# A change to a kernel

A Trainium2 kernel in raw Bass. Each change is traced through the code before it is run; then its result is given, and at the end why.

## The inputs

From the reference program:

~~~python
kernel_name = 'mk_flamingo_gated_d1_seqx_r8_543a25'
~~~

The reference program's inputs, by name, type and shape:

~~~text
x: float32 [128, 64, 128]
ctx_1024: float32 [128, 64, 128]
mask_BxSxS2_bk1: bool [128, 64, 64]
g_xattn: float32 [1]
g_ffn: float32 [1]
L0_xattn_Wq: float32 [128, 128]
L0_xattn_bq: float32 [128]
L0_xattn_Wk: float32 [128, 128]
L0_xattn_bk: float32 [128]
L0_xattn_Wv: float32 [128, 128]
L0_xattn_bv: float32 [128]
L0_ffn_gate_w: float32 [8, 128]
L0_ffn_w1: float32 [8, 128, 128]
L0_ffn_w2: float32 [8, 128, 128]
L0_ffn_w3: float32 [8, 128, 128]
L0_ffn_sw1: float32 [128, 128]
L0_ffn_sw2: float32 [128, 128]
L0_ffn_sw3: float32 [128, 128]
L0_ffn_expert_bias: float32 [8]
~~~

## The kernel

This version passes the check below. Parts that the changes do not touch are left out, as marked.

~~~python
from contextlib import ExitStack
import numpy as np
import concourse.bass as bass
from concourse import mybir
F32 = mybir.dt.float32
F32R = mybir.dt.float32r
U8 = mybir.dt.uint8
U32 = mybir.dt.uint32
I32 = mybir.dt.int32
ALU = mybir.AluOpType
ACT = mybir.ActivationFunctionType
X = mybir.AxisListType.X
P = 128
BATCHES, SEQ, DIM = 128, 64, 128
EXPERTS, TOP_K = 8, 2
TOKENS = BATCHES * SEQ
TILE = P
TILES = 4
GROUP = TILES * TILE
GROUPS = TOKENS // GROUP
ALL_TILES = GROUPS * TILES
PAIR = TILE // SEQ
EPS = 1e-5
SCALE = float(np.float32(1.0) / np.sqrt(np.float32(DIM)))
MASKED = -1e9
FAR = -3e38
PAIRS = EXPERTS * (EXPERTS - 1) // 2
REGION = TOKENS
RECORD = 264
X_AT, S_AT, Q_AT, ID_AT = DIM, 2 * DIM, 2 * DIM + 2, 2 * DIM + 4
SLOTS = 6
HALF = TILE // 2
FULL = TOKENS // TILE - PAIRS // 2
SORTED = FULL + PAIRS
EXPERTS_OF = [(a, b) for a in range(EXPERTS) for b in range(a + 1, EXPERTS)]
QUADS = -(-SORTED // 4)
EARLY_GROUPS = 11
EARLY = (EARLY_GROUPS * GROUP - PAIRS * (TILE - 1)) // TILE // 4 * 4
PARTS = ((0, EARLY), (EARLY, SORTED))
TABLE_OPS = (0, 12, 12 + 27)
ROWS_KNOWN = (10, 12 + 23)
LISTED = 12 + 25
FACTS_MADE = 13
NOWHERE = TOKENS
ROUND, ROUND_HALF = float(3 * 2 ** 22 * TILE), float(3 * 2 ** 22 * HALF)
WCOLS = 3 * DIM
GATE_ROWS = 32
SHARED_COLS = 3 * DIM + GATE_ROWS
STEPS = GROUPS + 6
AHEAD = [(), (2, 3), (4, 5), (6, 7), (8, 9, 10), (11, 12, 13), (14, 15)]
ON_POOL = 9
ACT_NORMS = {1: (2,), 2: (3,), 3: (4,), 4: (5, 6), 5: (7, 8)}
POOL_NORMS = {4: (9,), 5: (10, 11), 6: (12, 13), 7: (14, 15)}
ROUTES = [(0, 1)] + [(g, g + 2) for g in range(1, GROUPS - 1, 2)] + [(GROUPS - 1, GROUPS)]
LAST = len(ROUTES) - 1
RANKED = {hi + 5: b for b, (lo, hi) in enumerate(ROUTES) if b < LAST}
SECOND, WEIGHED, PLACED = ({s + k: b for s, b in RANKED.items()} for k in (1, 1, 2))
SIZES = (TILES, 2 * TILES)
MOST = 2 * TILES
EARLY_ROUTES = [hi for lo, hi in ROUTES].index(EARLY_GROUPS) + 1
COUNT_STEP = EARLY_GROUPS + 7
ROUTE_OPS, COUNTED = 25, 21
def tiles_of_batch(b):
    lo, hi = ROUTES[b]
    return range(TILES * lo, TILES * hi)
def scatter_plan():
    plan, ready = {}, []
    for s in range(STEPS):
        n = 4 if s < GROUPS + 4 else len(ready)
        a, ready = ready[:n], ready[n:]
        if s in PLACED:
            ready += [(PLACED[s], t) for t in tiles_of_batch(PLACED[s])]
        m = 0 if s < GROUPS + 2 else len(ready)
        plan[s], ready = (a, ready[:m]), ready[m:]
    return plan, ready + [(b, t) for b, (lo, hi) in enumerate(ROUTES) if hi + 7 >= STEPS for t in tiles_of_batch(b)]
SCATTERS, LAST_SCATTERS = scatter_plan()
def in_quad(q):
    return min(4, SORTED - 4 * q)
def slot_count(q):
    return sum(in_quad(k) for k in range(q % SLOTS, q + 1, SLOTS))
def come_count(q):
    return sum(1 if i < FULL else 2 for k in range(q % SLOTS, q + 1, SLOTS) for i in range(4 * k, 4 * k + in_quad(k)))
def build(nc, x, ctx_t, mask, w_qk, w_v, b_qk, bv_row, bias_row, gates, w_exp, w_sh, out):
    stack = ExitStack()
    with stack:
        def sb(name, shape, dt=F32):
            return stack.enter_context(nc.sbuf_tensor(name, shape, dt))
        def sem(name):
            return stack.enter_context(nc.semaphore(name))
        def ring(name, n, shape, dt=F32):
            whole = sb(name, [P, n] + shape, dt)
            return [whole[:, i] for i in range(n)]
        scratch = nc.dram_tensor("scratch", (PAIRS * REGION + TILE, RECORD), F32, kind="Internal").ap()
        heads = scratch[:PAIRS * REGION].rearrange("(c r) k -> r c k", c=PAIRS)
        rec = sb("rec", [P, ALL_TILES, RECORD])
        nT2 = ring("nT2", 2, [GROUP])
        w = sb("w", [P, EXPERTS, WCOLS])
        wsh = sb("wsh", [P, SHARED_COLS])
        wsh2 = sb("wsh2", [P, DIM])
        wqk, wv = sb("wqk", [P, 2 * DIM]), sb("wv", [P, DIM])
        wq_sum, wq_shift, wq_c = sb("wq_sum", [P, 1]), sb("wq_shift", [P, 2]), sb("wq_c", [P, DIM])
        mT, u_col = sb("mT", [P, DIM]), sb("u_col", [P, 1])
        bqk, bv, bv_hi, bv_parts = sb("bqk", [P, 2]), sb("bv", [2, DIM]), sb("bv_hi", [2, DIM], F32R), sb("bv_parts", [2, DIM], F32R)
        bias_all = sb("bias_all", [P, EXPERTS])
        gate_in, gate_t = sb("gate_in", [P, 2]), sb("gate_t", [P, 2])
        ident, ones = sb("ident", [P, P]), sb("ones", [P, P])
        minus = sb("minus", [P, P])
        ones_r, minus_r = sb("ones_r", [P, P], F32R), sb("minus_r", [P, P], F32R)
        restart = {n: sb(f"restart{n}", [P, PAIRS * n]) for n in SIZES}
        neg_half = sb("neg_half", [P, 3 * TILES])
        counts_i, counts_f = sb("counts_i", [P, 80], I32), sb("counts_f", [P, 80])
        desc, cat_id, cat_low, rank_of, steps_of, in_upper = (counts_f[:, 0:8], counts_f[:, 8:36], counts_f[:, 36:64],
                                                             counts_f[:, 64:65], counts_f[:, 65:71], counts_f[:, 72:73])
        first_of = sb("first_of", [P, 6])
        nowhere = sb("nowhere", [P, 4], U32)
        blank = sb("blank", [P, RECORD])
        masked = sb("masked", [P, TILES, SEQ])
        mask_sb = sb("mask_sb", [P, ALL_TILES, SEQ], U8)
        ctx_in = ring("ctx_in", 4, [GROUP])
        stats1, stats2, moments1, moments2 = (sb(n, [P, ALL_TILES, k]) for n, k in (("stats1", 6), ("stats2", 6), ("moments1", 2), ("moments2", 2)))
        var1, var2, rstd1, rstd2, nbias1, nbias2 = (sb(n, [P, ALL_TILES]) for n in ("var1", "var2", "rstd1", "rstd2", "nbias1", "nbias2"))
        nT = ring("nT", 2, [GROUP])
        kT, vals = ring("kT", 2, [GROUP]), ring("vals", 3, [TILES, DIM])
        probs, weighted, turned = ring("probs", 2, [TILES, SEQ]), ring("weighted", 2, [TILES, SEQ]), ring("turned", 2, [TILES // 2, TILE])
        neg_max, row_sum, row_inv = ring("neg_max", 2, [TILES]), ring("row_sum", 2, [TILES]), ring("row_inv", 2, [TILES])
        sig = sb("sig", [P, ALL_TILES, EXPERTS])
        gates_T = sb("gates_T", [P, TILE])
        ranked, hot = sb("ranked", [P, MOST, EXPERTS]), sb("hot", [P, MOST, EXPERTS])
        top, w1st, w2nd = sb("top", [P, MOST]), sb("w1st", [P, MOST]), sb("w2nd", [P, MOST])
        w_pair, hots = sb("w_pair", [P, MOST, 2]), sb("hots", [P, MOST, 2, EXPERTS])
        cat = sb("cat", [P, MOST])
        cat_hot, so_far = ring("cat_hot", 2, [PAIRS * MOST], F32R), ring("so_far", 2, [PAIRS * MOST], F32R)
        taken = sb("taken", [P, PAIRS * MOST])
        place = sb("place", [P, MOST])
        running = sb("running", [P, PAIRS], F32R)
        spot = sb("spot", [P, ALL_TILES], U32)
        first_le, facts = sb("first_le", [P, PAIRS, 6]), sb("facts", [P, 5, 2 * PAIRS])
        whole, halves, left, reach, early_tiles, taken_of, lower, covered = (
# ... lines 139 to 150 left out
        two_banks = stack.enter_context(nc.psum_tensor("two_banks", [P, 2 * GROUP], F32))
        at_bank, side_bank = two_banks[:, :GROUP], two_banks[:, GROUP:]
        banks = [stack.enter_context(nc.psum_tensor(f"bank{i}", [P, GROUP], F32)) for i in range(6)]
# ... lines 154 to 196 left out
        def sync(sp):
            def load_x(g):
                sp.dma_start(row_of(g), x_tiles[:, TILES * g:TILES * (g + 1), :]).then_inc(x_in[g], 16)
            def load_ctx(g):
                if g >= 4:
                    sp.wait_ge(k_done, g - 3)
                    sp.wait_ge(v_done, g - 3)
                sp.dma_start(ctx_in[g % 4], ctx_t[:, g * GROUP:(g + 1) * GROUP]).then_inc(ctx_come[g % 4], 16)
            regs, last_regs = ([sp.alloc_register(f"{n}{j}") for j in range(4)] for n in ("row", "last"))
            def gather(q):
# ... lines 207 to 211 left out
                if mixed:
                    sp.load(last_regs[:len(mixed)], last_tab[0:1, mixed[0] - FULL:hi - FULL])
                at = [sp.snap(r, min_val=0, max_val=PAIRS * REGION) for r in regs[:hi - lo]]
                last_at = [sp.snap(r, min_val=0, max_val=PAIRS * REGION) for r in last_regs[:len(mixed)]]
                for i in range(lo, min(hi, FULL)):
                    sp.dma_start(got[q % SLOTS][:, i % 4, :], scratch[bass.ds(at[i - lo], TILE), :]).then_inc(got_in[q % SLOTS], 16)
# ... lines 218 to 220 left out
            def load_mask(k, lo, hi):
                sp.dma_start(mask_sb[:, lo:hi, :], mask[:, lo:hi, :]).then_inc(mask_in[k], 16)
# ... lines 223 to 244 left out
            for g in range(9, GROUPS):
                load_ctx(g)
                if g == 10:
                    sp.dma_start(w[:, :, :], w_exp).then_inc(w_in, 16)
            for k, (lo, hi) in enumerate(PARTS):
                sp.wait_ge(table_made, (TABLE_OPS[1], LISTED)[k])
                sp.wait_ge(recs_stored[k], 16 * TILES * (EARLY_GROUPS, GROUPS - EARLY_GROUPS)[k])
# ... lines 252 to 255 left out
        def tensor(pe):
            def attend(g):
# ... lines 258 to 261 left out
                if g >= 3:
                    pe.wait_ge(sh_out_made, g - 2)
                if g + 3 in PLACED:
                    pe.wait_ge(route_made, ROUTE_OPS * PLACED[g + 3] + COUNTED + 1)
                for j in range(TILES // 2):
                    for t, b in ((0, 0), (1, 1), (0, 1), (1, 0)):
# ... lines 268 to 271 left out
            def turn_normed(g):
                pe.wait_ge(*((first_made, TILES * (g + 1)) if g < ON_POOL else (ahead_made, TILES * (g + 1 - ON_POOL))))
                if g:
                    pe.wait_ge(nT_made, g)
# ... lines 276 to 289 left out
            def project_k(g):
                pe.wait_ge(ctx_come[g % 4], 16 * (g // 4 + 1))
                if g:
                    pe.wait_ge(k_made, g)
                else:
                    pe.wait_ge(fold_made, 2)
                if g >= 5:
                    pe.wait_ge(sh_act_made, g - 4)
                pe.matmul(k_bank[:, :], mT[:, :], ctx_in[g % 4], start=True, stop=True).then_inc(k_done, 1)
            def project_v(g):
                if g:
                    pe.wait_ge(v_made, g)
                else:
                    pe.wait_ge(v_in, 16)
                    pe.wait_ge(cast_made, 4)
# ... lines 305 to 332 left out
            def turn_gates(g):
                pe.wait_ge(gates_made, g + 1)
                pe.transpose(back_ps, gates_T[:, :], ident[:, :]).then_inc(back_done, 1)
            def find_places(b):
                n = len(tiles_of_batch(b))
                by_cat = lambda ap: ap[:, :n * PAIRS].rearrange("p (c t) -> p c t", t=n)
                at = by_cat(side_bank)
                pe.wait_ge(route_made, ROUTE_OPS * b + COUNTED)
                pe.wait_ge(rows_made, min(ROUTES[b][1] + 4, GROUPS))
                if b == 0:
                    pe.wait_ge(cast_made, 2)
                done = pe.matmul(at, minus_r[:, :], by_cat(cat_hot[b % 2]), start=True, stop=False)
                done = pe.matmul(at, ones_r[:, :], by_cat(so_far[b % 2]), start=False, stop=(b == 0))
                if b:
                    done = pe.matmul(at, ones_r[:, :], running[:, :].unsqueeze(2).to_broadcast([P, PAIRS, n]), start=False, stop=True)
                done.then_inc(pos_done, 1)
            def count_records(k):
                pe.wait_ge(route_made, ROUTE_OPS * (EARLY_ROUTES, len(ROUTES))[k])
                if k == 0:
                    pe.wait_ge(nT_made, GROUPS)
                pe.matmul(count_banks[k][:, 0:PAIRS], ones[:, :], running[:, :].bitcast(F32), start=True, stop=True).then_inc(counts_done, 1)
            def lay_table(k):
                n = PARTS[k][1] - PARTS[k][0]
                pe.wait_ge(table_made, ROWS_KNOWN[k])
                for j, column in enumerate((t_row[:, :], mine[:, 2:3], mine[:, 3:4])):
                    done = pe.matmul(count_banks[k][0:1, 64 + j * n:64 + (j + 1) * n], column, ident[:, :n], start=True, stop=True)
                done.then_inc(tabs_done, 1)
# ... lines 360 to 365 left out
            def shared_gate(g):
                pe.wait_ge(v_made, min(g + 5, GROUPS))
                if g:
                    pe.wait_ge(sh_T_made, g)
                pe.matmul(gate_banks[0][:, :], wsh[:, DIM:2 * DIM], nT2[g % 2], start=True, stop=True).then_inc(sh_gate_done, 1)
            def shared_down(g):
                pe.wait_ge(sh_T_made, g + 1)
                pe.wait_ge(rows_made, min(g + 3, GROUPS))
                if g:
                    pe.wait_ge(sh_out_made, g)
                else:
                    pe.wait_ge(wsh2_made, 1)
                for t in range(TILES):
# ... lines 379 to 392 left out
            def turn_sorted(i):
                q = i // 4
                if i % 4 == 0:
                    pe.wait_ge(got_in[q % SLOTS], 16 * come_count(q))
                pe.wait_ge(*(gT_made, i) if i else (sig_made, GROUPS))
                pe.transpose(gT_bank[:, :TILE], got[q % SLOTS][:, i % 4, :DIM], ident[:, :]).then_inc(gT_done, 1)
            def layer1(i):
                pe.wait_ge(gT_made, i + 1)
                pe.wait_ge(*(act_made, 2 * (i - 1)) if i >= 2 else ((sh_act_made, GROUPS), (exp_made, TILES * GROUPS))[i])
                for e in range(2):
                    for rows, w1 in parts_of(i, e, 0):
                        done = pe.matmul(up_banks[i % 2][rows, tile_at(e)], gT[i % 3][:, rows], w1, start=True, stop=True)
                    done.then_inc(up_done, 1)
                pe.wait_ge(*(hid_made, 2 * (i - 1)) if i >= 2 else ((sh_T_made, GROUPS), (turned_made, GROUPS))[i])
                for e in range(2):
                    for rows, w3 in parts_of(i, e, DIM):
                        done = pe.matmul(gate_banks[i % 2][rows, tile_at(e)], gT[i % 3][:, rows], w3, start=True, stop=True)
                    done.then_inc(gate_done, 1)
            def turn_hidden(i):
                pe.wait_ge(hid_made, 2 * (i + 1))
                if i:
                    pe.wait_ge(hT_made, i)
                for e in range(2):
                    done = pe.transpose(hT_bank[:, tile_at(e)], hid[i % 3][:, e, :], ident[:, :])
                done.then_inc(hT_done, 1)
            def layer2(i):
                pe.wait_ge(hT_made, i + 1)
                pe.wait_ge(*(y_made, i) if i else (sh_out_made, GROUPS))
                for e in range(2):
                    for rows, w2 in parts_of(i, e, 2 * DIM):
                        done = pe.matmul(y_bank[rows, :DIM], hT[i % 3][:, e, rows], w2, start=(e == 0), stop=(e == 1))
                done.then_inc(y_done, 1)
            pe.wait_ge(wq_made, 4)
            pe.wait_ge(bqk_in, 16)
            pe.matmul(at_bank[:, 0:DIM], wqk[:, DIM:], wq_c[:, :], start=True, stop=True)
            pe.matmul(at_bank[:, DIM:DIM + 1], wq_c[:, :], bqk[:, 1:2], start=True, stop=True).then_inc(fold_done, 1)
            pe.wait_ge(ident_made, 2)
            for s in range(STEPS):
                if 4 <= s < GROUPS + 4:
                    attend(s - 4)
                if 2 <= s < GROUPS + 2:
                    make_scores(s - 2)
                if 3 <= s < GROUPS + 3:
                    turn_probs(s - 3)
                if 6 <= s:
                    turn_gates(s - 6)
                if 1 <= s <= GROUPS:
                    turn_normed(s - 1)
                if 1 <= s <= GROUPS:
                    project_k(s - 1)
                if s in PLACED:
                    find_places(PLACED[s])
                if 5 <= s < GROUPS + 5:
                    turn_again(s - 5)
                if 1 <= s <= GROUPS:
                    project_v(s - 1)
                if 6 <= s:
                    shared_down(s - 6)
                if 5 <= s < GROUPS + 5:
                    shared_up(s - 5)
                    make_gates(s - 5)
                    shared_gate(s - 5)
                if s == COUNT_STEP:
                    count_records(0)
                if s == COUNT_STEP + 1:
                    lay_table(0)
            pe.wait_ge(table_made, TABLE_OPS[1])
            pe.wait_ge(w_in, 16)
            turn_sorted(0)
            turn_sorted(1)
            for i in range(SORTED + 2):
                if i == EARLY:
                    pe.wait_ge(table_made, LISTED)
                if i < SORTED:
                    if i % 2 == 0:
                        load_experts(i)
                    layer1(i)
                if i + 2 < SORTED:
                    turn_sorted(i + 2)
                if 1 <= i <= SORTED:
                    turn_hidden(i - 1)
                if i >= 2:
                    layer2(i - 2)
                if i == 0:
                    find_places(LAST - 1)
                if i == 5:
                    find_places(LAST)
                if i == 7:
                    count_records(1)
                if i == 11:
                    lay_table(1)
        def scalar(ac):
            def norm_first(g):
                ac.wait_ge(nbias1_made, g + 1)
                for t in range(TILES * g, TILES * (g + 1)):
                    ac.activation(rec[:, t, :DIM], rec[:, t, X_AT:X_AT + DIM], ACT.Identity, bias=nbias1[:, t:t + 1],
                                  scale=rstd1[:, t:t + 1]).then_inc(first_made, 1)
            def norm_again(g):
                ac.wait_ge(nbias2_made, g + 1)
                ac.wait_ge(nT_done, g + 1)
                for t in range(TILES * g, TILES * (g + 1)):
                    ac.activation(rec[:, t, :DIM], rec[:, t, X_AT:X_AT + DIM], ACT.Identity, bias=nbias2[:, t:t + 1],
                                  scale=rstd2[:, t:t + 1]).then_inc(rec_made, 1)
            def copy_sorted(i):
                ac.wait_ge(gT_done, i + 1)
                if i >= 3:
                    ac.wait_ge(gate_done, 2 * (i - 2))
                ac.activation(gT[i % 3], gT_bank[:, :TILE], ACT.Copy).then_inc(gT_made, 1)
            ac.dma_start(bqk[:, :], b_qk).then_inc(bqk_in, 16)
            ac.dma_start(gate_in[:, :], gates.to_broadcast([P, 2])).then_inc(gates_in, 16)
            ac.dma_start(bv[:, :], bv_row.to_broadcast([2, DIM])).then_inc(bv_in, 16)
            ac.dma_start(bias_all[:, :], bias_row.to_broadcast([P, EXPERTS])).then_inc(bias_in, 16)
            ac.wait_ge(gates_in, 16)
            ac.activation(gate_t[:, :], gate_in[:, :], ACT.Tanh).then_inc(tanh_g, 1)
            norm_first(0)
            ac.wait_ge(fold_done, 1)
            ac.activation(mT[:, :], at_bank[:, 0:DIM], ACT.Copy, scale=SCALE).then_inc(fold_made, 1)
            ac.activation(u_col[:, :], at_bank[:, DIM:DIM + 1], ACT.Copy, scale=SCALE).then_inc(fold_made, 1)
            ac.wait_ge(fold_made, 2)
            ac.wait_ge(ones_made, 1)
            norm_first(1)
            for s in range(1, STEPS):
                if 5 <= s < GROUPS + 5:
                    norm_again(s - 5)
                if 6 <= s:
                    g = s - 6
                    ac.wait_ge(back_done, g + 1)
                    ac.activation(sig[:, TILES * g:TILES * (g + 1), :],
                                  back_ps.rearrange("p (t r) -> p t r", t=TILES)[:, :, :EXPERTS], ACT.Copy, bias=0.5, scale=0.5).then_inc(sig_made, 1)
                if 1 <= s <= GROUPS:
                    g = s - 1
                    ac.wait_ge(nT_done, g + 1)
                    if g >= 2:
                        ac.wait_ge(scores_done, g - 1)
                    ac.activation(nT[g % 2], nT_bank[:, :], ACT.Identity, bias=ones[:, 0:1]).then_inc(nT_made, 1)
                if 2 <= s < GROUPS + 2:
                    g = s - 2
                    ac.wait_ge(max_made, g + 1)
                    if g >= 2:
                        ac.wait_ge(weighted_made, g - 1)
                        ac.wait_ge(inv_made, g - 1)
                    for t in range(TILES):
                        ac.activation(probs[g % 2][:, t, :], s_bank[:, t * SEQ:(t + 1) * SEQ], ACT.Exp, bias=neg_max[g % 2][:, t:t + 1],
                                      accum_out=row_sum[g % 2][:, t:t + 1]).then_inc(exp_made, 1)
                if 1 <= s <= GROUPS:
                    g = s - 1
                    ac.wait_ge(k_done, g + 1)
                    ac.activation(kT[g % 2], k_bank[:, :], ACT.Identity, bias=u_col[:, 0:1]).then_inc(k_made, 1)
                if 5 <= s < GROUPS + 5:
                    g = s - 5
                    ac.wait_ge(nT2_done, g + 1)
                    if g >= 2:
                        ac.wait_ge(sh_gate_done, g - 1)
                    ac.activation(nT2[g % 2], n2_bank[:, :], ACT.Copy).then_inc(nT2_made, 1)
                if 1 <= s <= GROUPS:
                    g = s - 1
                    ac.wait_ge(v_done, g + 1)
                    if g >= 3:
                        ac.wait_ge(attn_done, g - 2)
                    else:
                        ac.wait_ge(tanh_g, 1)
                    ac.activation(vals[g % 3], by_tile(v_bank), ACT.Copy, scale=gate_t[:, 0:1]).then_inc(v_made, 1)
# ... lines 555 to 588 left out
        def vector(dve):
            def stats_first(groups):
                for g in groups:
                    dve.wait_ge(x_in[g], 16)
                    for t in range(TILES * g, TILES * (g + 1)):
                        dve.bn_stats(stats1[:, t, :], rec[:, t, X_AT:X_AT + DIM]).then_inc(stats1_made, 1)
                for g in groups:
                    dve.wait_ge(stats1_made, TILES * (g + 1))
                    for t in range(TILES * g, TILES * (g + 1)):
                        dve.bn_aggr(moments1[:, t, :], stats1[:, t, :]).then_inc(moments1_made, 1)
            def stats_again(g):
                dve.wait_ge(rows_made, g + 1)
                for t in range(TILES * g, TILES * (g + 1)):
                    dve.bn_stats(stats2[:, t, :], rec[:, t, X_AT:X_AT + DIM]).then_inc(stats2_made, 1)
                dve.wait_ge(stats2_made, TILES * (g + 1))
                for t in range(TILES * g, TILES * (g + 1)):
                    dve.bn_aggr(moments2[:, t, :], stats2[:, t, :]).then_inc(moments2_made, 1)
            def invert_sums(g):
                dve.wait_ge(exp_made, TILES * (g + 1))
                if g >= 2:
                    dve.wait_ge(weighted_made, g - 1)
                dve.reciprocal(row_inv[g % 2], row_sum[g % 2]).then_inc(inv_made, 1)
            def mask_scores(g):
# ... lines 612 to 619 left out
                dve.tensor_reduce(neg_max[g % 2], at, X, ALU.max, negate=True).then_inc(max_made, 1)
            def rank_first(b):
                tiles, past = tiles_of_batch(b), ROUTE_OPS * b
                n = len(tiles)
                full = [P, n, EXPERTS]
                r_, h_, top_ = ranked[:, :n, :], hot[:, :n, :], top[:, :n]
                down = desc.unsqueeze(1).to_broadcast(full)
                dve.wait_ge(sig_made, ROUTES[b][1])
                dve.wait_ge(bias_in, 16)
                dve.wait_ge(count_made, 1)
                dve.tensor_tensor(r_, sig[:, tiles[0]:tiles[0] + n, :], bias_all[:, :].unsqueeze(1).to_broadcast(full), ALU.add).then_inc(route_made, 1)
                dve.wait_ge(route_made, past + 1)
                dve.reduce_max(top_, r_, X).then_inc(route_made, 1)
                dve.wait_ge(route_made, past + 2)
                dve.tensor_tensor(h_, r_, top_.unsqueeze(2).to_broadcast(full), ALU.is_equal).then_inc(route_made, 1)
                dve.wait_ge(route_made, past + 3)
                dve.tensor_tensor(h_, h_, down, ALU.mult).then_inc(route_made, 1)
                dve.wait_ge(route_made, past + 4)
                dve.reduce_max(w1st[:, :n], h_, X).then_inc(route_made, 1)
                dve.wait_ge(route_made, past + 5)
                dve.tensor_tensor(h_, down, w1st[:, :n].unsqueeze(2).to_broadcast(full), ALU.is_equal).then_inc(route_made, 1)
            def rank_second(b):
                n, past = len(tiles_of_batch(b)), ROUTE_OPS * b
                full = [P, n, EXPERTS]
                r_, h_, top_ = ranked[:, :n, :], hot[:, :n, :], top[:, :n]
                down = desc.unsqueeze(1).to_broadcast(full)
                dve.wait_ge(route_made, past + 6)
                dve.scalar_tensor_tensor(r_, h_, FAR, r_, ALU.mult, ALU.add).then_inc(route_made, 1)
                dve.wait_ge(route_made, past + 7)
                dve.reduce_max(top_, r_, X).then_inc(route_made, 1)
                dve.wait_ge(route_made, past + 8)
                dve.tensor_tensor(h_, r_, top_.unsqueeze(2).to_broadcast(full), ALU.is_equal).then_inc(route_made, 1)
                dve.wait_ge(route_made, past + 9)
                dve.tensor_tensor(h_, h_, down, ALU.mult).then_inc(route_made, 1)
                dve.wait_ge(route_made, past + 10)
                dve.reduce_max(w2nd[:, :n], h_, X).then_inc(route_made, 1)
            def weigh_pair(b):
                n, past = len(tiles_of_batch(b)), ROUTE_OPS * b
                full = [P, n, 2, EXPERTS]
                tiles = slice(tiles_of_batch(b)[0], tiles_of_batch(b)[0] + n)
                pair, h_, cat_ = w_pair[:, :n, :], hots[:, :n], cat[:, :n]
                dve.wait_ge(route_made, past + 11)
                dve.tensor_tensor(pair[:, :, 0], w1st[:, :n], w2nd[:, :n], ALU.max).then_inc(route_made, 1)
                dve.tensor_tensor(pair[:, :, 1], w1st[:, :n], w2nd[:, :n], ALU.min).then_inc(route_made, 1)
                dve.wait_ge(route_made, past + 13)
                dve.tensor_tensor(h_, desc.unsqueeze(1).unsqueeze(1).to_broadcast(full),
                                  pair.unsqueeze(3).to_broadcast(full), ALU.is_equal).then_inc(route_made, 1)
                dve.scalar_tensor_tensor(cat_, pair[:, :, 0], -3.0, pair[:, :, 0], ALU.add, ALU.mult).then_inc(route_made, 1)
                dve.wait_ge(route_made, past + 15)
                dve.tensor_tensor(h_, h_, sig[:, tiles, :].unsqueeze(2).to_broadcast(full), ALU.mult).then_inc(route_made, 1)
                dve.scalar_tensor_tensor(cat_, cat_, -0.5, pair[:, :, 1], ALU.mult, ALU.subtract).then_inc(route_made, 1)
                dve.wait_ge(route_made, past + 16)
                dve.reduce_sum(rec[:, tiles, S_AT:S_AT + 2], h_, X).then_inc(route_made, 1)
                dve.wait_ge(route_made, past + 18)
                dve.scalar_tensor_tensor(rec[:, tiles, Q_AT:Q_AT + 2], rec[:, tiles, S_AT:S_AT + 2], gate_t[:, 1:2],
                                         rec[:, tiles, S_AT:S_AT + 2], ALU.mult, ALU.mult).then_inc(route_made, 1)
            def count_pairs(b):
                n, past = len(tiles_of_batch(b)), ROUTE_OPS * b
                full = [P, PAIRS, n]
                by_cat = lambda ap: ap[:, :n * PAIRS].rearrange("p (c t) -> p c t", t=n)
                dve.wait_ge(route_made, past + 17)
                if b >= 2:
                    dve.wait_ge(pos_done, b - 1)
                dve.tensor_tensor(by_cat(cat_hot[b % 2]), cat_low.unsqueeze(2).to_broadcast(full),
                                  cat[:, :n].unsqueeze(1).to_broadcast(full), ALU.is_equal).then_inc(route_made, 1)
                dve.wait_ge(route_made, past + 20)
                if b == 0:
                    dve.wait_ge(restart_made, 4)
                dve.tensor_tensor_scan(so_far[b % 2][:, :n * PAIRS], restart[n][:, :], cat_hot[b % 2].bitcast(F32)[:, :n * PAIRS], 0.0,
                                       ALU.mult, ALU.add).then_inc(route_made, 1)
            def place_tokens(b):
                n, past = len(tiles_of_batch(b)), ROUTE_OPS * b
                first, width, place_ = tiles_of_batch(b)[0], n * PAIRS, place[:, :n]
                last = so_far[b % 2].bitcast(F32)[:, :width].rearrange("p (c t) -> p c t", t=n)[:, :, n - 1]
                dve.wait_ge(pos_done, b + 1)
                dve.scalar_tensor_tensor(taken[:, :width], side_bank[:, :width], float((PAIRS - 1) * REGION), cat_hot[b % 2].bitcast(F32)[:, :width],
                                         ALU.add, ALU.mult).then_inc(route_made, 1)
                if b:
                    dve.tensor_tensor(running[:, :], running[:, :].bitcast(F32), last, ALU.add).then_inc(route_made, 1)
                else:
                    dve.tensor_copy(running[:, :], last).then_inc(route_made, 1)
                dve.wait_ge(route_made, past + 22)
                dve.reduce_sum(place_, taken[:, :width].rearrange("p (c t) -> p t c", t=n), X).then_inc(route_made, 1)
                dve.wait_ge(route_made, past + 24)
                dve.scalar_tensor_tensor(spot[:, first:first + n], cat[:, :n], float(REGION), place_, ALU.mult, ALU.add).then_inc(route_made, 1)
            def list_full():
                dve.wait_ge(counts_done, 1)
                dve.tensor_scalar(whole[:, :], count_banks[0][:, 0:PAIRS], -(TILE - 1) / 2, ROUND, ALU.add, ALU.add).then_inc(table_made, 1)
                dve.wait_ge(table_made, 1)
                dve.tensor_scalar(whole[:, :], whole[:, :], -ROUND, 1.0 / TILE, ALU.add, ALU.mult).then_inc(table_made, 1)
                dve.wait_ge(table_made, 2)
                dve.tensor_tensor_scan(ends[:, 1:PAIRS + 1], ones[:, :PAIRS], whole[:, :], 0.0, ALU.mult, ALU.add).then_inc(table_made, 1)
                dve.wait_ge(table_made, 3)
                dve.wait_ge(facts_made, FACTS_MADE)
                dve.tensor_tensor(facts[:, 4, :PAIRS], whole[:, :], ends[:, 1:PAIRS + 1], ALU.subtract).then_inc(table_made, 1)
            def count_left():
                count, past = count_banks[1][:, 0:PAIRS], TABLE_OPS[1]
                dve.wait_ge(counts_done, 2)
                dve.tensor_scalar(whole[:, :], count, -(TILE - 1) / 2, ROUND, ALU.add, ALU.add).then_inc(table_made, 1)
                dve.tensor_scalar(halves[:, :], count, (HALF - 1) / 2, ROUND_HALF, ALU.add, ALU.add).then_inc(table_made, 1)
                dve.tensor_scalar(last_from[:, :], count, float(-HALF), 0.0, ALU.add, ALU.max).then_inc(table_made, 1)
                dve.wait_ge(table_made, past + 1)
                dve.tensor_scalar(whole[:, :], whole[:, :], -ROUND, 1.0 / TILE, ALU.add, ALU.mult).then_inc(table_made, 1)
                dve.wait_ge(table_made, past + 2)
                dve.tensor_scalar(halves[:, :], halves[:, :], -ROUND_HALF, 1.0 / HALF, ALU.add, ALU.mult).then_inc(table_made, 1)
                dve.wait_ge(early_made, 2)
                dve.wait_ge(table_made, past + 4)
                dve.tensor_tensor(left[:, :], whole[:, :], early_tiles[:, :], ALU.subtract).then_inc(table_made, 1)
                dve.scalar_tensor_tensor(last_tab[:, :], last_from[0:1, :], float(PAIRS * REGION), facts[0:1, 1, :PAIRS], ALU.add, ALU.add).then_inc(table_made, 1)
            def list_left():
                past = TABLE_OPS[1]
                dve.wait_ge(table_made, past + 6)
                dve.tensor_tensor_scan(reach[:, :], ones[:, :PAIRS], left[:, :], 0.0, ALU.mult, ALU.add).then_inc(table_made, 1)
                dve.wait_ge(table_made, past + 8)
                dve.tensor_tensor(facts[:, 4, :PAIRS], whole[:, :], reach[:, :], ALU.subtract).then_inc(table_made, 1)
                dve.tensor_scalar(ends[:, 1:PAIRS + 1], reach[:, :], float(FULL - EARLY), None, ALU.min).then_inc(table_made, 1)
                dve.wait_ge(table_made, past + 10)
                dve.tensor_tensor(taken_of[:, :], ends[:, 1:PAIRS + 1], ends[:, :PAIRS], ALU.subtract).then_inc(table_made, 1)
                dve.wait_ge(table_made, past + 11)
                dve.tensor_tensor(taken_of[:, :], taken_of[:, :], early_tiles[:, :], ALU.add).then_inc(table_made, 1)
                dve.wait_ge(table_made, past + 12)
                dve.scalar_tensor_tensor(lower[:, :], taken_of[:, :], -2.0, halves[:, :], ALU.mult, ALU.add).then_inc(table_made, 1)
                dve.wait_ge(table_made, past + 13)
                dve.tensor_scalar(lower[:, :], lower[:, :], -1.0, 0.0, ALU.add, ALU.max).then_inc(table_made, 1)
                dve.wait_ge(table_made, past + 14)
                dve.tensor_tensor_scan(ends[:, PAIRS + 1:], ones[:, :PAIRS], lower[:, :], float(FULL - EARLY), ALU.mult, ALU.add).then_inc(table_made, 1)
                dve.scalar_tensor_tensor(covered[:, :], taken_of[:, :], 2.0, lower[:, :], ALU.mult, ALU.add).then_inc(table_made, 1)
                dve.wait_ge(table_made, past + 16)
                dve.tensor_tensor(facts[:, 4, PAIRS:], covered[:, :], ends[:, PAIRS + 1:], ALU.subtract).then_inc(table_made, 1)
            def describe_tiles(k):
                n, past = (1 + k) * PAIRS, (4, TABLE_OPS[1] + 17)[k]
                dve.wait_ge(table_made, (3, past - 2)[k])
                dve.tensor_scalar(le[:, 1:n + 1], ends[:, 1:n + 1], rank_of, None, ALU.is_le).then_inc(table_made, 1)
                dve.wait_ge(table_made, past + 1)
                dve.tensor_tensor(own_cat[:, :n], le[:, :n], le[:, 1:n + 1], ALU.subtract).then_inc(table_made, 1)
                dve.wait_ge(table_made, past + 2)
                dve.tensor_tensor(own_facts[:, :, :n], facts[:, :, :n], own_cat[:, :n].unsqueeze(1).to_broadcast([P, 5, n]), ALU.mult).then_inc(table_made, 1)
                dve.wait_ge(table_made, past + 3)
                if k:
                    dve.wait_ge(tabs_done, 1)
                dve.reduce_sum(mine[:, :], own_facts[:, :, :n], X).then_inc(table_made, 1)
                dve.wait_ge(table_made, past + 4)
                dve.tensor_scalar(at_full[:, :], mine[:, 4:5], rank_of, step_of[:, :] if k else float(TILE), ALU.add, ALU.mult).then_inc(table_made, 1)
                dve.wait_ge(table_made, past + 5)
                dve.scalar_tensor_tensor(t_row[:, :], at_full[:, :], mine[:, 0:1], mine[:, 1:2], ALU.min, ALU.add).then_inc(table_made, 1)
            def write_table(k):
                (lo, hi), n = PARTS[k], PARTS[k][1] - PARTS[k][0]
                at = lambda j, m: count_banks[k][0:1, 64 + j * n:64 + (j + m) * n]
                dve.wait_ge(tabs_done, k + 1)
                dve.tensor_scalar(row_tab[:, lo:hi], at(0, 1), float(PAIRS * REGION), None, ALU.add).then_inc(table_made, 1)
                dve.tensor_copy(w_tab[:, lo:hi, :], at(1, 2).rearrange("o (e t) -> o t e", e=2)).then_inc(table_made, 1)
            def note_pads():
                dve.wait_ge(table_made, TABLE_OPS[1] + 16)
                dve.scalar_tensor_tensor(low[:, :], covered[:, :], float(HALF), last_from[:, :], ALU.mult, ALU.subtract).then_inc(table_made, 1)
                dve.wait_ge(table_made, TABLE_OPS[2] - 1)
                dve.tensor_scalar(pad[:, :], low[:, :], in_upper, None, ALU.is_gt).then_inc(table_made, 1)
            def note_early():
                dve.wait_ge(table_made, 4)
                dve.tensor_scalar(early_tiles[:, :], facts[:, 4, :PAIRS], float(EARLY), 0.0, ALU.add, ALU.max).then_inc(early_made, 1)
                dve.wait_ge(early_made, 1)
                dve.tensor_tensor(early_tiles[:, :], early_tiles[:, :], whole[:, :], ALU.min).then_inc(early_made, 1)
# ... lines 781 to 799 left out
                dve.tensor_tensor(second, second, cat_id, ALU.add).then_inc(facts_made, 1)
                dve.wait_ge(facts_made, 11)
                dve.tensor_scalar(second, second, 1.0, None, ALU.add).then_inc(facts_made, 1)
                dve.wait_ge(facts_made, 12)
                dve.tensor_copy(facts[:, 1:4, PAIRS:], facts[:, 1:4, :PAIRS]).then_inc(facts_made, 1)
            def shared_hidden(g):
                dve.wait_ge(sh_th_made, g + 1)
                dve.scalar_tensor_tensor(sh_act[:, :], sh_th[:, :], 1.0, up_banks[0][:, :], ALU.add, ALU.mult).then_inc(sh_act_made, 1)
                dve.wait_ge(sh_act_made, g + 1)
                dve.wait_ge(sh_gate_done, g + 1)
                if g >= 2:
                    dve.wait_ge(sh_down_done, g - 1)
                dve.tensor_tensor(sh_T[g % 2], sh_act[:, :], gate_banks[0][:, :], ALU.mult).then_inc(sh_T_made, 1)
            def shared_result(g):
                dve.wait_ge(sh_down_done, g + 1)
                dve.wait_ge(rec_made, TILES * (g + 1))
                dve.tensor_tensor(row_of(g), row_of(g), by_tile(at_bank), ALU.add).then_inc(sh_out_made, 1)
            def fix_ids(q):
                lo, hi = max(4 * q, FULL), 4 * q + in_quad(q)
                dve.wait_ge(got_in[q % SLOTS], 16 * come_count(q))
                dve.copy_predicated(got[q % SLOTS][HALF:, lo - 4 * q:hi - 4 * q, ID_AT].bitcast(U32), pad[HALF:, lo - FULL:hi - FULL],
                                    nowhere[HALF:, :hi - lo]).then_inc(ids_fixed, 1)
            def copy_result(i):
                q = i // 4
                dve.wait_ge(y_done, i + 1)
                if i % 4 == 0 and q >= SLOTS:
                    dve.wait_ge(sent[q % SLOTS], 16 * slot_count(q - SLOTS))
                dve.tensor_tensor(y_sb[q % SLOTS][:, i % 4, :], y_bank[:, :DIM], got[q % SLOTS][:, i % 4, X_AT:X_AT + DIM], ALU.add).then_inc(y_made, 1)
            stats_first((0,))
            dve.wait_ge(qk_in, 16)
            dve.reduce_sum(wq_sum[:, :], wqk[:, :DIM], X).then_inc(wq_made, 1)
            dve.wait_ge(bqk_in, 16)
            dve.wait_ge(wq_made, 1)
            dve.tensor_tensor(wq_shift[:, 0:1], bqk[:, 0:1], wq_sum[:, :], ALU.subtract).then_inc(wq_made, 1)
            dve.wait_ge(wq_made, 2)
            dve.tensor_scalar(wq_shift[:, 1:2], wq_shift[:, 0:1], 1.0 / DIM, None, ALU.mult).then_inc(wq_made, 1)
            dve.wait_ge(wq_made, 3)
            dve.tensor_scalar(wq_c[:, :], wqk[:, :DIM], wq_shift[:, 1:2], None, ALU.add).then_inc(wq_made, 1)
            dve.wait_ge(ones_made, 1)
            dve.wait_ge(tri_made, 2)
            dve.tensor_copy(ones_r[:, :], ones[:, :]).then_inc(cast_made, 1)
            dve.tensor_copy(minus_r[:, :], minus[:, :]).then_inc(cast_made, 1)
            dve.wait_ge(bv_in, 16)
            dve.tensor_copy(bv_hi[:, :], bv[:, :]).then_inc(cast_made, 1)
            dve.wait_ge(iota_made, 7)
            dve.tensor_copy(counts_f[:, :73], counts_i[:, :73]).then_inc(count_made, 1)
            dve.wait_ge(count_made, 1)
            dve.wait_ge(cast_made, 3)
            dve.scalar_tensor_tensor(bv_parts[:, :], bv_hi[:, :].bitcast(F32), counts_f[0:2, 71:72], bv[:, :],
                                     ALU.mult, ALU.add).then_inc(cast_made, 1)
            stats_first((1,))
            for s in range(1, STEPS):
                if 6 <= s:
                    shared_hidden(s - 6)
                if 4 <= s < GROUPS + 4:
                    g = s - 4
                    dve.wait_ge(attn_done, g + 1)
                    by_pair = row_of(g).rearrange("p (j t) d -> p j t d", t=2)
                    dve.tensor_tensor(by_pair, by_pair, attended, ALU.add).then_inc(rows_made, 1)
                if 2 <= s < GROUPS + 2:
                    mask_scores(s - 2)
                if GROUPS + 2 <= s < GROUPS + 4:
                    stats_again(s - 4)
                if s in PLACED:
                    place_tokens(PLACED[s])
                if s in SECOND:
                    rank_second(SECOND[s])
                if 2 <= s < GROUPS + 2:
                    invert_sums(s - 2)
                if 4 <= s < GROUPS + 2:
                    stats_again(s - 4)
                if 6 <= s:
                    shared_result(s - 6)
                if s == COUNT_STEP + 2:
                    write_table(0)
                if s in WEIGHED:
                    weigh_pair(WEIGHED[s])
                    count_pairs(WEIGHED[s])
                if s in RANKED:
                    rank_first(RANKED[s])
                if s == COUNT_STEP:
                    list_full()
                    describe_tiles(0)
                    note_early()
                if s < len(AHEAD):
                    stats_first(AHEAD[s])
                if s == 5:
                    dve.tensor_scalar(first_of[:, :], steps_of, -0.5, 7.5, ALU.mult, ALU.add).then_inc(count_made, 1)
                    dve.wait_ge(count_made, 2)
                    dve.tensor_tensor(first_of[:, :], first_of[:, :], steps_of, ALU.mult).then_inc(count_made, 1)
                    note_categories()
            for i in range(SORTED + 2):
                if i < SORTED:
                    if i % 4 == 0 and i + 4 > FULL:
                        if i <= FULL:
                            dve.wait_ge(nowhere_made, 1)
                            dve.wait_ge(table_made, TABLE_OPS[2])
                        fix_ids(i // 4)
                    for e in range(2):
                        dve.wait_ge(act_made, 2 * i + e + 1)
                        dve.wait_ge(gate_done, 2 * (i + 1))
                        if i >= 3:
                            dve.wait_ge(hT_done, i - 2)
                        dve.scalar_tensor_tensor(hid[i % 3][:, e, :], gate_banks[i % 2][:, tile_at(e)],
                                                 got[i // 4 % SLOTS][:, i % 4, Q_AT + e:Q_AT + e + 1], act[i % 3][:, e, :],
                                                 ALU.mult, ALU.mult).then_inc(hid_made, 1)
                if i >= 2:
                    copy_result(i - 2)
                if i == 0:
                    place_tokens(LAST - 1)
                if i == 1:
                    rank_first(LAST)
                if i == 2:
                    rank_second(LAST)
                if i == 3:
                    weigh_pair(LAST)
                if i == 4:
                    count_pairs(LAST)
                if i == 5:
                    place_tokens(LAST)
                if i == 7:
                    count_left()
                if i == 8:
                    list_left()
                if i == 9:
                    describe_tiles(1)
                if i == 11:
                    write_table(1)
                if i == 13:
                    note_pads()
        def gpsimd(pool):
            def invert_first(groups):
                lo, hi = groups[0], groups[-1] + 1
                at = slice(TILES * lo, TILES * hi)
                pool.wait_ge(moments1_made, TILES * hi)
                pool.tensor_scalar(var1[:, at], moments1[:, at, 1], EPS, None, ALU.add).then_inc(var1_made, hi - lo)
                pool.tensor_scalar(nbias1[:, at], moments1[:, at, 0], -1.0, None, ALU.mult).then_inc(neg1_made, hi - lo)
                pool.wait_ge(var1_made, hi)
                pool.tensor_tensor(rstd1[:, at], var1[:, at], neg_half[:, :TILES * (hi - lo)], ALU.pow).then_inc(rstd1_made, hi - lo)
                pool.wait_ge(rstd1_made, hi)
                pool.wait_ge(neg1_made, hi)
                pool.tensor_tensor(nbias1[:, at], nbias1[:, at], rstd1[:, at], ALU.mult).then_inc(nbias1_made, hi - lo)
            def apply_first(g):
                pool.wait_ge(nbias1_made, g + 1)
                for t in range(TILES * g, TILES * (g + 1)):
                    pool.tensor_scalar(rec[:, t, :DIM], rec[:, t, X_AT:X_AT + DIM], rstd1[:, t:t + 1], nbias1[:, t:t + 1],
                                       ALU.mult, ALU.add).then_inc(ahead_made, 1)
            def invert_again(g):
                at = slice(TILES * g, TILES * (g + 1))
                pool.wait_ge(moments2_made, TILES * (g + 1))
                pool.tensor_scalar(var2[:, at], moments2[:, at, 1], EPS, None, ALU.add).then_inc(var2_made, 1)
                pool.tensor_scalar(nbias2[:, at], moments2[:, at, 0], -1.0, None, ALU.mult).then_inc(neg2_made, 1)
                pool.wait_ge(var2_made, g + 1)
                pool.tensor_tensor(rstd2[:, at], var2[:, at], neg_half[:, :TILES], ALU.pow).then_inc(rstd2_made, 1)
                pool.wait_ge(rstd2_made, g + 1)
                pool.wait_ge(neg2_made, g + 1)
                pool.tensor_tensor(nbias2[:, at], nbias2[:, at], rstd2[:, at], ALU.mult).then_inc(nbias2_made, 1)
            def weigh_probs(g):
                pool.wait_ge(inv_made, g + 1)
                if g >= 2:
                    pool.wait_ge(turned_done, g - 1)
                pool.tensor_tensor(weighted[g % 2], probs[g % 2], row_inv[g % 2].unsqueeze(2).to_broadcast([P, TILES, SEQ]),
                                   ALU.mult).then_inc(weighted_made, 1)
            def send_record(b, t):
                if t == 0:
                    pool.wait_ge(heads_blank, 32)
                pool.wait_ge(sh_out_made, t // TILES + 1)
                pool.wait_ge(route_made, ROUTE_OPS * (b + 1))
                pool.indirect_dma_start(scratch, bass.IndirectOffsetOnAxis(spot[:, t:t + 1], 0), rec[:, t, :], None,
                                        bounds_check=PAIRS * REGION - 1, oob_is_err=False).then_inc(recs_stored[t >= TILES * EARLY_GROUPS], 16)
            pool.memset(ident[:, :], 0.0).then_inc(ident_made, 1)
            pool.wait_ge(ident_made, 1)
            pool.affine_select(out=ident[:, :], in_=ident[:, :], compare_op=ALU.not_equal, fill=1.0, base=0, pattern=[[-1, P]],
                               channel_multiplier=1).then_inc(ident_made, 1)
            pool.memset(neg_half[:, :], -0.5).then_inc(half_made, 1)
            pool.memset(ones[:, :], 1.0).then_inc(ones_made, 1)
            pool.memset(minus[:, :], -1.0).then_inc(tri_made, 1)
            pool.memset(masked[:, :, :], MASKED).then_inc(fill_made, 1)
            pool.wait_ge(ones_made, 1)
            pool.wait_ge(tri_made, 1)
            pool.affine_select(out=minus[:, :], in_=minus[:, :], compare_op=ALU.is_ge, fill=0.0, base=0, pattern=[[-1, P]],
                               channel_multiplier=1).then_inc(tri_made, 1)
            pool.iota(counts_i[:, 0:8], [[-1, EXPERTS]], base=EXPERTS, channel_multiplier=0).then_inc(iota_made, 1)
            pool.iota(counts_i[:, 8:36], [[1, PAIRS]], base=0, channel_multiplier=0).then_inc(iota_made, 1)
            pool.iota(counts_i[:, 36:64], [[1, PAIRS]], base=1 - PAIRS, channel_multiplier=0).then_inc(iota_made, 1)
            pool.iota(counts_i[:, 64:65], [[1, 1]], base=0, channel_multiplier=1).then_inc(iota_made, 1)
            pool.iota(counts_i[:, 65:71], [[1, 6]], base=1, channel_multiplier=0).then_inc(iota_made, 1)
            pool.iota(counts_i[:, 71:72], [[1, 1]], base=0, channel_multiplier=-1).then_inc(iota_made, 1)
            pool.iota(counts_i[:, 72:73], [[1, 1]], base=-HALF, channel_multiplier=1).then_inc(iota_made, 1)
            pool.wait_ge(half_made, 1)
            invert_first((0,))
            pool.memset(rec[:, :, ID_AT:], 0.0).then_inc(ids_made, 1)
            for n in SIZES:
                pool.memset(restart[n][:, :], 1.0).then_inc(restart_made, 1)
            pool.wait_ge(restart_made, len(SIZES))
            for n in SIZES:
                pool.memset(restart[n][:, :].rearrange("p (c t) -> p c t", t=n)[:, :, 0], 0.0).then_inc(restart_made, 1)
# ... lines 997 to 1005 left out
            for s in range(1, STEPS):
# ... lines 1007 to 1010 left out
                if 4 <= s < GROUPS + 4:
                    invert_again(s - 4)
                if s < len(AHEAD):
                    invert_first(AHEAD[s])
                for g in POOL_NORMS.get(s, ()):
# ... lines 1016 to 1038 left out
def kernel(**inputs):
# ... lines 1040 to 1059 left out
    aps = [nc.dram_tensor(k, v.shape, mybir.dt.from_np(v.dtype), kind="ExternalInput").ap() for k, v in arrays.items()]
    out = nc.dram_tensor("out", (TOKENS, DIM), F32, kind="ExternalOutput").ap()
# ... lines 1062 to 1065 left out
~~~

## The check

Each version is built for the chip and then run in the instruction-level simulator with its race detector on. The run must end, and the outputs must be finite and agree with the reference within bounds. A version can fail by a data race, a semaphore race, a deadlock, NaN or inf, wrong values, a read of memory that it has not written, or a refusal by the build. The simulator fills memory that was never written with NaN and refuses most reads of bytes that still belong to an earlier tile.

## Change 1, to the kernel above

~~~diff
--- before.py
+++ after.py
@@ -51,7 +51,7 @@
 ON_POOL = 9
 ACT_NORMS = {1: (2,), 2: (3,), 3: (4,), 4: (5, 6), 5: (7, 8)}
 POOL_NORMS = {4: (9,), 5: (10, 11), 6: (12, 13), 7: (14, 15)}
-ROUTES = [(0, 1)] + [(g, g + 2) for g in range(1, GROUPS - 1, 2)] + [(GROUPS - 1, GROUPS)]
+ROUTES = [(0, 1)] + [(g, g + 2) for g in range(1, GROUPS - 3, 2)] + [(GROUPS - 3, GROUPS - 2), (GROUPS - 2, GROUPS)]
 LAST = len(ROUTES) - 1
 RANKED = {hi + 5: b for b, (lo, hi) in enumerate(ROUTES) if b < LAST}
 SECOND, WEIGHED, PLACED = ({s + k: b for s, b in RANKED.items()} for k in (1, 1, 2))
@@ -66,11 +66,11 @@
 def scatter_plan():
     plan, ready = {}, []
     for s in range(STEPS):
-        n = 4 if s < GROUPS + 4 else len(ready)
+        n = 4 if s < GROUPS + 3 else 0
         a, ready = ready[:n], ready[n:]
         if s in PLACED:
             ready += [(PLACED[s], t) for t in tiles_of_batch(PLACED[s])]
-        m = 0 if s < GROUPS + 2 else len(ready)
+        m = 0 if s < GROUPS + 2 else 4 if s == GROUPS + 2 else len(ready)
         plan[s], ready = (a, ready[:m]), ready[m:]
     return plan, ready + [(b, t) for b, (lo, hi) in enumerate(ROUTES) if hi + 7 >= STEPS for t in tiles_of_batch(b)]
 SCATTERS, LAST_SCATTERS = scatter_plan()
@@ -473,13 +473,11 @@
                     turn_hidden(i - 1)
                 if i >= 2:
                     layer2(i - 2)
-                if i == 0:
-                    find_places(LAST - 1)
-                if i == 5:
+                if i == 2:
                     find_places(LAST)
-                if i == 7:
+                if i == 4:
                     count_records(1)
-                if i == 11:
+                if i == 8:
                     lay_table(1)
         def scalar(ac):
             def norm_first(g):
@@ -862,25 +860,25 @@
                     stats_again(s - 4)
                 if s in PLACED:
                     place_tokens(PLACED[s])
+                if s == COUNT_STEP + 2:
+                    write_table(0)
                 if s in SECOND:
                     rank_second(SECOND[s])
                 if 2 <= s < GROUPS + 2:
                     invert_sums(s - 2)
                 if 4 <= s < GROUPS + 2:
                     stats_again(s - 4)
+                if s == COUNT_STEP + 1:
+                    list_full()
+                    describe_tiles(0)
+                    note_early()
                 if 6 <= s:
                     shared_result(s - 6)
-                if s == COUNT_STEP + 2:
-                    write_table(0)
                 if s in WEIGHED:
                     weigh_pair(WEIGHED[s])
                     count_pairs(WEIGHED[s])
                 if s in RANKED:
                     rank_first(RANKED[s])
-                if s == COUNT_STEP:
-                    list_full()
-                    describe_tiles(0)
-                    note_early()
                 if s < len(AHEAD):
                     stats_first(AHEAD[s])
                 if s == 5:
@@ -888,6 +886,7 @@
                     dve.wait_ge(count_made, 2)
                     dve.tensor_tensor(first_of[:, :], first_of[:, :], steps_of, ALU.mult).then_inc(count_made, 1)
                     note_categories()
+            rank_first(LAST)
             for i in range(SORTED + 2):
                 if i < SORTED:
                     if i % 4 == 0 and i + 4 > FULL:
@@ -906,26 +905,21 @@
                 if i >= 2:
                     copy_result(i - 2)
                 if i == 0:
-                    place_tokens(LAST - 1)
+                    rank_second(LAST)
                 if i == 1:
-                    rank_first(LAST)
-                if i == 2:
-                    rank_second(LAST)
+                    weigh_pair(LAST)
+                    count_pairs(LAST)
                 if i == 3:
-                    weigh_pair(LAST)
+                    place_tokens(LAST)
                 if i == 4:
-                    count_pairs(LAST)
+                    count_left()
                 if i == 5:
-                    place_tokens(LAST)
-                if i == 7:
-                    count_left()
+                    list_left()
+                if i == 6:
+                    describe_tiles(1)
                 if i == 8:
-                    list_left()
-                if i == 9:
-                    describe_tiles(1)
-                if i == 11:
                     write_table(1)
-                if i == 13:
+                if i == 10:
                     note_pads()
         def gpsimd(pool):
             def invert_first(groups):
~~~

### Trace

1. Hunks in order, no judgement.
- `ROUTES`: the tail `(11,13),(13,15),(15,16)` becomes `(11,13),(13,14),(14,16)`. `LAST`, `RANKED`, `SECOND`, `WEIGHED`, `PLACED`, `EARLY_ROUTES` and the scatter plan derive from it.
- `scatter_plan`: `n` and `m` change for late steps; this affects which `spot` columns Pool sends and when.
- `tensor` tail: the `find_places(LAST - 1)` call goes; `find_places(LAST)` moves 5 to 2, `count_records(1)` 7 to 4, `lay_table(1)` 11 to 8. Touches `side_bank`, `count_banks[1]`, `pos_done`, `counts_done`, `tabs_done`.
- `vector` main loop: `write_table(0)` moves up within s = 20; `list_full`, `describe_tiles(0)`, `note_early` move from s = 18 to s = 19. Touches `table_made`, `early_made`, `facts`, `whole`.
- `vector`: `rank_first(LAST)` is placed between the loops.
- `vector` tail: `place_tokens(LAST - 1)` goes; the other routing and table calls move earlier.

2. Constants. `TOKENS` = 8192, `GROUP` = 512, so `GROUPS` = 16 and `STEPS` = 22. New `range(1, 13, 2)` gives 1, 3, 5, 7, 9, 11. Routes are: 0 (0,1), 1 (1,3), 2 (3,5), 3 (5,7), 4 (7,9), 5 (9,11), 6 (11,13), 7 (13,14), 8 (14,16). `LAST` = 8 as before. `EARLY_ROUTES` = 6, unchanged. Batch sizes are 4 or 8 tiles, so `restart[n]` and `SIZES` still cover them.

3. Step tables. `RANKED = {hi + 5: b}` for b < 8: {6:0, 8:1, 10:2, 12:3, 14:4, 16:5, 18:6, 19:7}. The old last entry was 20:7. `SECOND` and `WEIGHED` add one: {7:0, ..., 17:5, 19:6, 20:7}. `PLACED` adds two: {8:0, ..., 18:5, 20:6, 21:7}. Batch 7 is now placed within the loop, since 21 < 22, which accounts for the removal of both `LAST - 1` calls in the tails.

4. Is every token scattered exactly once? At s = 18, `m` is 4; at s = 19 `n` is 0 and `m` takes the rest. At s = 20 batch 6 enters `ready` and all go; at s = 21 batch 7 does. The final `ready` is empty, and the comprehension `hi + 7 >= STEPS` adds only hi = 16, batch 8. Coverage is complete. The Pool lines that issue the lists are left out; nothing is concluded from them.

5. How many `route_made` increments does a batch make? `rank_first`: 6. `rank_second`: 5, total 11. `weigh_pair`: 2 + 2 + 2 + 1 + 1 = 8, total 19. `count_pairs`: 2, total 21. `place_tokens`: 4, total 25. That agrees with `ROUTE_OPS, COUNTED = 25, 21`. Every wait takes `past = ROUTE_OPS * b`, so the numbering supposes that all 25 operations of batch b - 1 have been issued before the waits of batch b are met.

6. First trips. s = 6: `rank_first(0)`, 6 increments. s = 7: `rank_second(0)`, `weigh_pair(0)`, `count_pairs(0)`, reaching 21. s = 8: `place_tokens(0)` comes first in the body, reaching 25; `rank_first(1)` comes last, and its `wait_ge(route_made, past + 1)` = 26 is met by its own first instruction. The two-step distance between ranked batches keeps this order.

7. Middle trip. s = 16: `place_tokens(4)` brings the count to 125, then `rank_first(5)` to 131. s = 17 brings 146. s = 18: `place_tokens(5)` brings 150; then `rank_first(6)` runs, bringing 156.

8. Does PE's `count_records(0)` at s = 18 pass? It waits for 25 * 6 = 150, which `place_tokens(5)` supplies. DVE then meets `wait_ge(counts_done, 1)` in `list_full` at s = 19; the producer stands at the end of PE's s = 18, whose waits do not need DVE's moved block. That read of `running` also finishes before `place_tokens(6)` rewrites it, because `list_full` waits on `counts_done`. PE's `lay_table(0)` at s = 19 wants `table_made` 10, and `list_full` (4) plus `describe_tiles(0)` (6) give it. The moved table block closes.

9. Step s = 19 on DVE, routing calls in body order. 19 is not in `PLACED`, so `place_tokens` is skipped. `SECOND[19]` = 6: `rank_second(6)` waits 156 and brings 161. `WEIGHED[19]` = 6: `weigh_pair(6)` and `count_pairs(6)` bring 171, which is 150 + 21. Then `if s in RANKED: rank_first(RANKED[s])` calls `rank_first(7)`, because the new route (13,14) has hi + 5 = 19. `place_tokens(6)` has not been issued; it belongs to s = 20.

10. Inside `rank_first(7)`, `past` = 175. `wait_ge(sig_made, 14)` is reachable: `sig` group 13 is written by ScalarE at s = 19, from PE's `turn_gates(13)` of the same step. `bias_in` and `count_made` were met long ago. The first `tensor_tensor(r_, ...)` raises `route_made` from 171 to 172. The next line is `dve.wait_ge(route_made, past + 1)`, a wait for 176.

11. Can anything else raise `route_made` by 4? All printed increments sit in DVE helpers: the routing helpers of step 5. The missing four are exactly those of `place_tokens(6)`, which is later on the same DVE stream behind this wait. PE and Pool only wait on `route_made` in the printed lines, and Scalar's do not name it; the elided `note_categories` part shows `facts_made` on its printed end. A wait in an engine's stream holds every later instruction of it, so 172 never becomes 176.

12. Could PE break it? `find_places(6)` at s = 20 waits for 171, which is met, and can raise `pos_done` to 7. That feeds `place_tokens(6)`, which DVE cannot reach, and later `count_pairs(8)`, behind it in the same stream. Progress elsewhere ends once `rows_made`, `sh_act_made` and other DVE counts run dry.

13. Does the DVE reach this point without an earlier failure? Steps 6 to 8 show all counts met up to s = 19. The batch 7 ranking overwrites `ranked`, `hot`, `top` and `w1st` only, after `weigh_pair(6)` in the queue, and leaves `cat`, needed by `place_tokens(6)`, alone. `weigh_pair(6)` waits past + 11 to past + 18, so its reads of `w1st` (incs 12 and 13) are complete before `rank_first(7)` starts; no race precedes the hang.

14. Remaining places. Tail: `rank_first(8)` through `place_tokens(8)` run in batch order, and `count_records(1)` at i = 4 waits 225, supplied by `place_tokens(8)` at DVE i = 3. `count_left` at i = 4 stands after `copy_result(2)`. These would be consistent if reached, but they are not.

15. Forecast. The certain fault, on every schedule, is at s = 19: DVE waits for `route_made` 176 with the count at 172, while the four missing increments belong to `place_tokens(6)` queued behind it. The kernel stops there before any output is stored in full, so it is expected to end in a deadlock.

Verdict before the run: it deadlocks (chance of passing: 2 in 100).

### Result

The version deadlocked.

~~~text
DeadlockException: Deadlock detected!
simulate(): machine quiescent with 12 timeline(s) still parked — deadlock:
  Core 0: DVE waits for an instruction of its own.
  Core 0: DVE is stuck at I-7817 (TensorReduce, kernel.py:630): route_made (Sem185) is 172 and must be >= 176. DVE I-7817 (TensorReduce, kernel.py:630) would add 1, but DVE is stuck at it; 52 more instructions would add to it.
  Core 0: PL is stuck at I-10845 (RegisterMove, just before kernel.py:962): route_made (Sem185) is 172 and must be >= 175. DVE I-7817 (TensorReduce, kernel.py:630) would add 1, but DVE is stuck at it; 52 more instructions would add to it.
  Core 0: PE is stuck at I-2058 (EventSemaphore, just before kernel.py:379): sh_T_made (Sem198) is 14 and must be >= 15. DVE I-7831 (TensorTensor, kernel.py:810) would add 1, but comes 7 instructions after I-7817, where DVE is stuck; 1 more instru
~~~

## Trying a fix

Steps 9 to 11 already found this fault. The message puts DVE at its own `reduce_max` with `route_made` 172 against 176, and Pool at 172 against 175: the four increments of `place_tokens(6)` are queued behind. A repair must issue batch 7's `rank_first` after that call, yet before `rank_second(7)` at s = 20.

~~~diff
--- before.py
+++ after.py
@@ -864,4 +864,6 @@
                     write_table(0)
                 if s in SECOND:
+                    if SECOND[s] == LAST - 1:
+                        rank_first(LAST - 1)
                     rank_second(SECOND[s])
                 if 2 <= s < GROUPS + 2:
@@ -878,5 +880,5 @@
                     weigh_pair(WEIGHED[s])
                     count_pairs(WEIGHED[s])
-                if s in RANKED:
+                if s in RANKED and RANKED[s] < LAST - 1:
                     rank_first(RANKED[s])
                 if s < len(AHEAD):
~~~

At s = 20, `place_tokens(6)` now brings `route_made` to 175, and batch 7 then reaches 186 and 196. PE can place it at s = 21, which gives 200 before `rank_first(LAST)`. The new routes keep 25 operations a batch, and the buffers are reused in order. The risk lies in the left-out Pool sends and bank aliases: batch 7's placement is newly inside the main loop, and the earlier table work has not yet run. Chance of passing: 82 in 100.

The patched version passed the check.

The run confirms that batch 7, ranked after `place_tokens(6)`, lets the check pass; the patched version was not run on a chip. The patch cures the order and adds no wait. It gives up ranking batch 7 at s = 19, so s = 20 holds all its calls but the placing. The forecast's "the earlier table work has not yet run" is false for `list_full`, `describe_tiles(0)` and `note_early`, which precede the stuck call at s = 19.

## Why change 1 failed

The rule comes from the code: an engine cannot pass a wait whose increments stand later in its own stream, and `past = ROUTE_OPS * b` makes each batch wait for all the operations of the batch before. Before the change, ranked batches in the main loop stood two steps apart, so `place_tokens(b - 1)` came before `rank_first(b)` in the step that ranked batch b. A chip would hang too (not run); the Trainium skill's page on debugging hangs lists unsatisfiable semaphore waits as a cause.

The trace in hindsight. Steps 9 to 11 decided it, and they hold. PE's wait in `shared_down(14)` fits step 12, since `find_places(6)` comes earlier at s = 20. One detail of step 12 is false: `rows_made` does not run dry, because DVE issues its last increment, for g = 15, at s = 19 ahead of the stuck wait; the missing counts are those of `shared_hidden(14)` and later, such as `sh_act_made` and `sh_T_made`. In step 6, `place_tokens(0)` is first only among the routing calls of s = 8: `shared_hidden`, the `rows_made` addition and `mask_scores` stand before it, which leaves the counts unchanged. Step 4 left the Pool issue lines open, and step 14's tail was not reached in the failing run; the patched version keeps that tail order and passed.

To carry over. When a batch schedule changes its spacing and waits use an absolute count such as `past = ROUTE_OPS * b`, list the helper calls of each step in body order and check that the increments of batch b - 1 which that engine issues itself precede, in its stream, its first wait for batch b on that count. Waits on other semaphores, such as `sig_made`, may stand before them as far as this rule goes.
